# A change to a kernel

A Trainium2 kernel in raw Bass. Each change is traced through the code before it is run; then its result is given, and at the end why.

## The kernel

This version passes the check below. Parts that the changes do not touch are left out, as marked.

~~~python
from contextlib import ExitStack
import numpy as np
import concourse.bass as bass
from concourse import mybir
P = 128
F32 = mybir.dt.float32
F32R = mybir.dt.float32r
BF16 = mybir.dt.bfloat16
U32 = mybir.dt.uint32
I32 = mybir.dt.int32
ALU = mybir.AluOpType
ACT = mybir.ActivationFunctionType
AX = mybir.AxisListType
MIX = 0.6
EPS = 1e-5
def build(nc, x, ctx, g_xattn, g_ffn, mix_w, mix_b, wg, W, bias, out):
    B, S, H = x.shape
    D = ctx.shape[2]
    E = W.shape[0]
    N = B * S
    T = N // P
    K = H // P
    DC = D // P
    TB = S // P
    RING = 4
    assert (K, TB, DC) == (8, 8, 2) and T % RING == 0
    SLOTS = (N + E * (P - 1)) // P + 1
    assert SLOTS % RING == 0
    TAB = SLOTS + RING
    HALF = 512
    KH = K // 2
    G = 2 * K
    WP = 4
    NOBODY = 2 * N
    META = 4
    CG = 4
    NCG = T // CG
# ... lines 38 to 40 left out
    x1_rows = nc.dram_tensor("x1_rows", [N, H], F32, kind="Internal").ap()
    x1_t = x1_rows.rearrange("(b p c) h -> b c p h", b=B, c=TB)
    tok_rows = nc.dram_tensor("tok_rows", [N, META], F32, kind="Internal").ap()
    def tile_of(rows, t):
        return rows[bass.ds(t // TB, 1), bass.ds(t % TB, 1)].rearrange("b c p h -> (b c p) h")
    def group_of(rows, g):
        return rows[bass.ds(g // 2, 1), bass.ds(g % 2, 1)].rearrange("b a p h -> (b a p) h")
    w_blocks = W.rearrange("e (j p) h -> e j p h", p=P)
    st = ExitStack()
    with st:
        def sb(name, shape, dt=F32, where=st):
            return where.enter_context(nc.sbuf_tensor(name, shape, dt))
        def sem(name):
            return st.enter_context(nc.semaphore(name))
        ident = sb("ident", [P, P])
        w_raw = sb("w_raw", [P, K, H])
        bias_bc = sb("bias_bc", [P, 2, H])
        meta_gat = sb("meta_gat", [P, RING, META])
        slot_row = sb("slot_row", [P, TAB], U32)
        gather_row = sb("gather_row", [P, RING], U32)
        scatter_row = sb("scatter_row", [P, RING], U32)
        n_filled = sb("n_filled", [1, 1], I32)
        slot_tab = sb("slot_tab", [1, 2, TAB], I32)
        zone1 = ExitStack()
        with zone1:
            x_in = sb("x_in", [P, RING, H], F32, zone1)
            ctx_in = sb("ctx_in", [P, 2, CG * D], F32, zone1)
            ctx_tr = sb("ctx_tr", [P, CG, DC, P], F32, zone1)
            x1_tr = sb("x1_tr", [P, K, P], F32, zone1)
            zone1_end = nc.sbuf_base
        x_gat = sb("x_gat", [P, RING, H])
        xn = sb("xn", [P, H])
        xt_hi = sb("xt_hi", [P, K, P], F32R)
        xt_lo = sb("xt_lo", [P, K, P], F32R)
        res = sb("res", [P, 2, H])
        assert zone1_end <= nc.sbuf_base
        zone2 = ExitStack()
        with zone2:
            sb("even_weights", [P, 2, K, H], F32, zone2)
            tiles_zone = ExitStack()
            with tiles_zone:
                x1 = sb("x1", [P, RING, H], F32, tiles_zone)
                sig = sb("sig", [P, 2, H], F32, tiles_zone)
                sj = sb("sj", [P, 2, P, TB], F32, tiles_zone)
                tiles_end = nc.sbuf_base
            lane_hot = sb("lane_hot", [P, T, P], F32, zone2)
            slot_hot = sb("slot_hot", [P, T, TAB], F32, zone2)
            slot_val = sb("slot_val", [P, T, TAB], F32, zone2)
            sb("gap", [P, (tiles_end - nc.sbuf_base) // 4], F32, zone2)
            def sa(name, shape, dt=F32):
                return sb(name, shape, dt, zone2)
            ones = sa("ones", [P, P])
            ones_bf = sa("ones_bf", [P, P], BF16)
            rank_f = sa("rank_f", [P, P])
            rank_w = sa("rank_w", [P, P], BF16)
            wcol = sa("wcol", [P, 2 * DC])
            wj_bc = sa("wj_bc", [P, DC, P])
            gates = sa("gates", [P, 3])
            th = sa("th", [P, 2])
            c_sig = sa("c_sig", [P, 1])
            c_ln = sa("c_ln", [P, 1])
            half_b = sa("half_b", [P, 1])
            minus_half = sa("minus_half", [P, T])
            wg_sb = sa("wg_sb", [P, K, E])
            wg_mean = sa("wg_mean", [P, E])
            wg_c = sa("wg_c", [P, K, E])
            ln_raw = sa("ln_raw", [P, RING, 2, 6])
            ln_mv = sa("ln_mv", [P, RING, 2])
            ln_rs = sa("ln_rs", [P, RING, 4])
            ln_b = sa("ln_b", [P, RING])
            x1_raw = sa("x1_raw", [P, RING, 2, 6])
            si = sa("si", [P, T])
            mv_ring = sa("mv_ring", [P, RING, 2])
            x1_mv = sa("x1_mv", [P, T, 2])
            iota_lane = sa("iota_lane", [P, P])
            iota_slot = sa("iota_slot", [P, TAB])
            iota_full = sa("iota_full", [P, T])
            iota_pick = sa("iota_pick", [P, E])
            pick = sa("pick", [P, E, T])
            onehot = sa("onehot", [P, E, T], BF16)
            scaled = sa("scaled", [P, E, T])
            upto = sa("upto", [P, E, T])
            place = sa("place", [P, E, T])
            seg = sa("seg", [P, E, T])
            full = sa("full", [P, E, T])
            top = sa("top", [P, T])
            top_pick = sa("top_pick", [P, T])
            esum = sa("esum", [P, T])
            rstd = sa("rstd", [P, T])
            pos = sa("pos", [P, T], I32)
            slot = sa("slot", [P, T], I32)
            lane = sa("lane", [P, T], I32)
            row = sa("row", [P, T])
            tok = sa("tok", [P, T, META])
            n_slots = sa("n_slots", [P, E])
            slot_end = sa("slot_end", [P, E])
            slot_start = sa("slot_start", [P, E])
            first_slot = sa("first_slot", [1, E])
            cmp_a = sa("cmp_a", [1, TAB, E])
            cmp_b = sa("cmp_b", [1, TAB, E])
            tab_f = sa("tab_f", [1, 3, TAB])
            zone2_end = nc.sbuf_base
        wt = sb("wt", [P, 2, 2, K, H], F32R)
        assert zone2_end <= nc.sbuf_base
        bank = [st.enter_context(nc.psum_tensor(f"bank{i}", [P, HALF], F32)) for i in range(8)]
        out_ps = bank[0:2]
        xt_ps = bank[2:4]
        w_ps = bank[4:8]
        ctx_ps, sj_ps, si_ps, mean_ps, lg_ps = bank[0:2], bank[4], bank[5], bank[6], bank[7]
        rank_ps, total_ps = bank[0][:, 0:E * T], bank[0][:, E * T:2 * E * T]
        row_ps = bank[1]
        x_landed = [sem(f"x_landed{r}") for r in range(RING)]
        ctx_landed = [sem(f"ctx_landed{r}") for r in range(2)]
        x1_stored = [sem(f"x1_stored{r}") for r in range(RING)]
        w_landed = [sem(f"w_landed{j}") for j in range(K)]
        row_landed = [sem(f"row_landed{r}") for r in range(RING)]
        row_stored = [sem(f"row_stored{r}") for r in range(2)]
        meta_landed = [sem(f"meta_landed{r}") for r in range(RING)]
        gates_landed = sem("gates_landed")
        wcol_landed = sem("wcol_landed")
        wg_landed = sem("wg_landed")
        bias_landed = sem("bias_landed")
        tok_stored = sem("tok_stored")
        pool_step = sem("pool_step")
        dve_step = sem("dve_step")
        pool_passed = sem("pool_passed")
        dve_passed = sem("dve_passed")
        masks_ready = sem("masks_ready")
        tanh_ready = sem("tanh_ready")
        scales_ready = sem("scales_ready")
        wj_ready = sem("wj_ready")
        mean_ready = sem("mean_ready")
        wgc_ready = sem("wgc_ready")
        ctx_turned = sem("ctx_turned")
        ctx_copied = sem("ctx_copied")
        sj_summed = sem("sj_summed")
        sj_ready = sem("sj_ready")
        sig_ready = sem("sig_ready")
        raw_ready = sem("raw_ready")
        mv_ready = sem("mv_ready")
        lin_ready = sem("lin_ready")
        x1_ready = sem("x1_ready")
        raw1_ready = sem("raw1_ready")
        mv1_ready = sem("mv1_ready")
        mv_kept = sem("mv_kept")
        x1_turned = sem("x1_turned")
        x1_copied = sem("x1_copied")
        logits_ready = sem("logits_ready")
        iotas_ready = sem("iotas_ready")
        onehot_ready = sem("onehot_ready")
        less_max = sem("less_max")
        rstd_ready = sem("rstd_ready")
        scaled_ready = sem("scaled_ready")
        exp_ready = sem("exp_ready")
        gate_ready = sem("gate_ready")
        ranks_ready = sem("ranks_ready")
        slots_ready = sem("slots_ready")
        hot_ready = sem("hot_ready")
        rows_summed = sem("rows_summed")
        rows_ready = sem("rows_ready")
        slots_told = sem("slots_told")
        w_turned = sem("w_turned")
        w_hi_ready = sem("w_hi_ready")
        w_lo_ready = sem("w_lo_ready")
        xn_ready = sem("xn_ready")
        xt_turned = [sem(f"xt_turned{g}") for g in range(2)]
# ... lines 207 to 213 left out
        LAST = T // RING - 1
        CTX_LOOPS = NCG - 2
        Q = T // 4
        W0_FIRST, W0_SECOND = 2, 4
        @block.sync
        def _(sp):
# ... lines 220 to 223 left out
            sp.dma_start(gates[:, 2:3], mix_b.unsqueeze(0).to_broadcast([P, 1])).then_inc(gates_landed, 16)
            with nc.allow_non_contiguous_dma(reason="512 weights, once, as columns"):
                sp.dma_start(wcol[:, :], mix_w.rearrange("a (c p) -> p (a c)", p=P)).then_inc(wcol_landed, 16)
            for r in range(RING):
# ... lines 228 to 230 left out
            sp.dma_start(ctx_in[:, 0, :], group_of(ctx_t, 2)).then_inc(ctx_landed[0], 16)
            def tiles(i, ctx_par=None, more_x=True):
                for r in range(RING):
                    t = RING * i + r
                    sp.wait_ge(x1_ready, t + 1)
                    if more_x:
                        sp.dma_start(x_in[:, r, :], tile_of(x_t, t + RING)).then_inc(x_landed[r], 16)
                    sp.dma_start(tile_of(x1_t, t), x1[:, r, :]).then_inc(x1_stored[r], 16)
                    if r == 0 and ctx_par is not None:
                        sp.wait_ge(ctx_turned, i + 2)
                        sp.dma_start(ctx_in[:, ctx_par, :], group_of(ctx_t, i + 3)).then_inc(ctx_landed[ctx_par], 16)
                    if isinstance(i, int) and i >= LAST - 1:
                        j = RING * (i - LAST + 1) + r
                        sp.dma_start(w_raw[:, j, :], w_blocks[0, j]).then_inc(w_landed[j], 16)
# ... lines 245 to 255 left out
            def load_weights(e):
                for j in range(K):
                    sp.wait_ge(w_turned, G * (e - 1) + 2 * j + 2)
                    sp.dma_start(w_raw[:, j, :], w_blocks[e, j]).then_inc(w_landed[j], 16)
            def load_bias(e):
                sp.wait_ge(w_lo_ready, G * e + 1)
                sp.dma_start(bias_bc[:, bass.ds(e % 2, 1), :].rearrange("p a h -> p (a h)"),
                             bias[bass.ds(e, 1), :].to_broadcast([P, H])).then_inc(bias_landed, 16)
            load_weights(1)
            with sp.Fori(1, E - 1) as e:
# ... lines 266 to 269 left out
        def _(pool):
            steps = [0]
            def link(ins):
                steps[0] += 1
                ins.then_inc(pool_step, 1)
                pool.wait_ge(pool_step, steps[0])
# ... lines 276 to 282 left out
            link(nc.gpsimd.affine_select(out=rank_f[:, :], in_=ones[:, :], compare_op=ALU.is_gt, fill=0.0,
                                         base=0, pattern=[[1, P]], channel_multiplier=-1))
            nc.gpsimd.tensor_scalar(rank_w[:, :], rank_f[:, :], -1.0, None, ALU.add).then_inc(masks_ready, 1)
            pool.wait_ge(scales_ready, 1)
            def settled(done, value):
                pool.wait_ge(done, value)
                pool.sem_inc(pool_passed, 1)
            def linear(t, r):
                first = steps[0] + 5 * t
                settled(mv_ready, t + 1)
                nc.gpsimd.tensor_scalar(ln_rs[:, r, 0:1], ln_mv[:, r, 1:2], EPS, None, ALU.add).then_inc(pool_step, 1)
                settled(pool_step, first + 1)
                nc.gpsimd.tensor_tensor(ln_rs[:, r, 1:2], ln_rs[:, r, 0:1], minus_half[:, 0:1],
# ... lines 296 to 299 left out
                settled(pool_step, first + 3)
                nc.gpsimd.tensor_scalar(ln_rs[:, r, 3:4], ln_rs[:, r, 2:3], 1.0, None, ALU.add).then_inc(pool_step, 1)
                nc.gpsimd.tensor_scalar(ln_b[:, r:r + 1], ln_mv[:, r, 0:1], ln_rs[:, r, 2:3], -1.0,
                                        ALU.mult, ALU.mult).then_inc(pool_step, 1)
# ... lines 304 to 314 left out
            nc.gpsimd.iota(row[:, :].rearrange("p (b c) -> p b c", c=TB), [[S, B], [1, TB]], base=-NOBODY,
                           channel_multiplier=TB, allow_small_or_imprecise_dtypes=True).then_inc(iotas_ready, 1)
            with pool.Fori(0, T // RING) as i:
                for r in range(RING):
# ... lines 319 to 324 left out
            link(nc.gpsimd.tensor_tensor(tok[:, :, 2], x1_mv[:, :, 0], rstd[:, :], ALU.mult))
            nc.gpsimd.tensor_scalar(tok[:, :, 2], tok[:, :, 2], -1.0, None, ALU.mult).then_inc(rstd_ready, 1)
            pool.wait_ge(less_max, 1)
            nc.gpsimd.tensor_tensor(scaled[:, :, :], scaled[:, :, :], rstd[:, :].unsqueeze(1).to_broadcast([P, E, T]),
# ... lines 329 to 337 left out
            def gather(t, r, nth):
                nc.gpsimd.tensor_copy(gather_row[:, r:r + 1], slot_row[:, bass.ds(t, 1)]).then_inc(pool_step, 1)
                settled(pool_step, base + nth + 1)
                nc.gpsimd.indirect_dma_start(
                    out=x_gat[:, r, :], out_offset=None, in_=x1_rows,
                    in_offset=bass.IndirectOffsetOnAxis(ap=gather_row[:, r:r + 1], axis=0),
                    bounds_check=N - 1, oob_is_err=False).then_inc(row_landed[r], 16)
                nc.gpsimd.indirect_dma_start(
                    out=meta_gat[:, r, :], out_offset=None, in_=tok_rows,
                    in_offset=bass.IndirectOffsetOnAxis(ap=gather_row[:, r:r + 1], axis=0),
                    bounds_check=N - 1, oob_is_err=False).then_inc(meta_landed[r], 16)
            def scatter(t, r, nth):
                nc.gpsimd.tensor_copy(scatter_row[:, r:r + 1], slot_row[:, bass.ds(t, 1)]).then_inc(pool_step, 1)
                settled(pool_step, base + nth + 1)
                nc.gpsimd.indirect_dma_start(
                    out=out_rows, out_offset=bass.IndirectOffsetOnAxis(ap=scatter_row[:, r:r + 1], axis=0),
                    in_=res[:, r % 2, :], in_offset=None,
                    bounds_check=N - 1, oob_is_err=False).then_inc(row_stored[r % 2], 16)
            AHEAD = RING - 1
            for r in range(AHEAD):
                gather(r, r, r)
            pool.wait_ge(slots_told, 1)
            with pool.Fori(0, SLOTS // RING) as i:
                for r in range(RING):
                    t = RING * i + r
                    kind = pool.value_load(slot_tab[0:1, 0, bass.ds(t, 1)], min_val=0, max_val=2)
                    with pool.If(kind > 0):
                        settled(res_ready[1], t)
                        gather(t + AHEAD, (r + AHEAD) % RING, AHEAD + 2 * t)
                        pool.wait_ge(res_ready[0], t + 1)
                        settled(res_ready[1], t + 1)
                        scatter(t, r, AHEAD + 2 * t + 1)
                    with pool.Else():
                        pool.nop()
            filled = pool.value_load(n_filled[0:1, 0:1], min_val=E, max_val=SLOTS - 1)
# ... lines 373 to 375 left out
        def _(act):
            act.wait_ge(gates_landed, 48)
            nc.scalar.activation(th[:, :], gates[:, 0:2], ACT.Tanh).then_inc(tanh_ready, 1)
            def ctx_copy(g):
                act.wait_ge(ctx_turned, g + 1)
                for b in range(2):
                    last = nc.scalar.activation(
                        ctx_tr[:, 2 * b:2 * b + 2, :, :].rearrange("p c d n -> p (c d n)"), ctx_ps[b][:, :], ACT.Copy)
                last.then_inc(ctx_copied, 1)
            def sj_copy(g):
                act.wait_ge(sj_summed, g + 1)
                nc.scalar.activation(
                    sj[:, bass.ds((g // 2) % 2, 1), :, bass.ds(CG * (g % 2), CG)].rearrange("p a n c -> p c (a n)"),
                    sj_ps[:, :].rearrange("p (c n) -> p c n", c=CG), ACT.Identity, bias=half_b[:, 0:1])
                nc.scalar.activation(si[:, bass.ds(CG * g, CG)], si_ps[:, 0:CG], ACT.Identity,
                                     bias=half_b[:, 0:1]).then_inc(sj_ready, 1)
            def sigmoid(t, r):
                act.wait_ge(sj_ready, 2 * (t // TB) + 2)
                nc.scalar.activation(
                    sig[:, r % 2, :], sj[:, bass.ds((t // TB) % 2, 1), :, :].rearrange("p a n c -> p (a n c)"),
                    ACT.Sigmoid, bias=si[:, bass.ds(t, 1)]).then_inc(sig_ready, 1)
            act.wait_ge(scales_ready, 1)
            for g in range(2):
                ctx_copy(g)
                sj_copy(g)
            sigmoid(0, 0)
            def tiles(i, more_ctx, last=False):
                for r in range(RING):
                    t = RING * i + r
                    if more_ctx and r == 0:
                        ctx_copy(i + 2)
                    if not (last and r == RING - 1):
                        act.wait_ge(x1_ready, t)
                        sigmoid(t + 1, (r + 1) % RING)
                    if more_ctx and r == 1:
                        sj_copy(i + 2)
                    for g in range(2):
                        act.wait_ge(x1_turned, 2 * t + g + 1)
                        nc.scalar.activation(x1_tr[:, KH * g:KH * (g + 1), :].rearrange("p k n -> p (k n)"),
                                             xt_ps[g][:, :], ACT.Copy).then_inc(x1_copied, 1)
            with act.Fori(0, CTX_LOOPS) as i:
                tiles(i, True)
            for i in range(CTX_LOOPS, LAST):
                tiles(i, False)
            tiles(LAST, False, last=True)
            def cut_high(e, g, par):
                act.wait_ge(w_turned, G * e + g + 1)
                j, kh = g // 2, g % 2
                nc.scalar.activation(
                    wt[:, bass.ds(par, 1), 0, KH * kh:KH * (kh + 1), P * j:P * (j + 1)]
                    .rearrange("p a k o -> p (a k) o"),
                    w_ps[g % WP][:, :].rearrange("p (k o) -> p k o", k=KH), ACT.Copy).then_inc(w_hi_ready, 1)
            def normalise(t, r):
                act.wait_ge(row_landed[r], 16 * ((t - r) // RING + 1))
                act.wait_ge(meta_landed[r], 16 * ((t - r) // RING + 1))
                nc.scalar.activation(xn[:, :], x_gat[:, r, :], ACT.Identity,
                                     bias=meta_gat[:, r, 2:3], scale=meta_gat[:, r, 1:2]).then_inc(xn_ready, 1)
            def xt_high(t, g, first=False):
                act.wait_ge(xt_turned[g], t + 1)
                if not first:
                    act.wait_ge(xt_used if g == 0 else sum_ready[1], t)
                nc.scalar.activation(xt_hi[:, KH * g:KH * (g + 1), :].rearrange("p k n -> p (k n)"),
                                     xt_ps[g][:, :], ACT.Copy).then_inc(xt_hi_ready[g], 1)
            for g in range(WP):
                cut_high(0, g, 0)
            act.wait_ge(scaled_ready, 1)
            nc.scalar.activation(scaled[:, :, :], scaled[:, :, :], ACT.Exp).then_inc(exp_ready, 1)
            for g in range(WP, 12):
# ... lines 444 to 447 left out
            for g in range(2):
                xt_high(0, g, first=True)
            act.wait_ge(slots_told, 1)
            with act.Fori(0, SLOTS // RING) as i:
                for r in range(RING):
                    t = RING * i + r
                    kind = act.value_load(slot_tab[0:1, 0, bass.ds(t, 1)], min_val=0, max_val=2)
                    with act.If(kind > 1):
                        e = act.value_load(slot_tab[0:1, 1, bass.ds(t, 1)], min_val=0, max_val=E - 1)
                        par = act.snap((e + 1) % 2)
                        normalise(t + 1, (r + 1) % RING)
                        for g in range(12):
                            cut_high(e + 1, g, par)
                        xt_high(t + 1, 0)
                        for g in range(12, G):
                            cut_high(e + 1, g, par)
                        xt_high(t + 1, 1)
                    with act.Else():
                        with act.If(kind > 0):
                            normalise(t + 1, (r + 1) % RING)
# ... lines 468 to 473 left out
        def _(dve):
            steps = [0]
            def link(ins):
                steps[0] += 1
                ins.then_inc(dve_step, 1)
                dve.wait_ge(dve_step, steps[0])
            dve.wait_ge(tanh_ready, 1)
            nc.vector.tensor_scalar(c_sig[:, :], th[:, 0:1], MIX, None, ALU.mult)
            nc.vector.tensor_scalar(c_ln[:, :], th[:, 0:1], 1.0 - MIX, None, ALU.mult)
            nc.vector.tensor_scalar(half_b[:, :], gates[:, 2:3], 0.5, None, ALU.mult).then_inc(scales_ready, 1)
            dve.wait_ge(wcol_landed, 16)
            for c in range(DC):
                last = nc.vector.tensor_copy(wj_bc[:, c, :], wcol[:, DC + c:DC + c + 1].to_broadcast([P, P]))
            last.then_inc(wj_ready, 1)
            dve.wait_ge(mean_ready, 1)
            link(nc.vector.tensor_reduce(wg_mean[:, :], mean_ps[:, 0:K * E].rearrange("p (k e) -> p e k", k=K),
# ... lines 490 to 494 left out
            def settled(done, value):
                dve.wait_ge(done, value)
                dve.sem_inc(dve_passed, 1)
            def stats(t, r):
                dve.wait_ge(x_landed[r], 16 * ((t - r) // RING + 1))
                nc.vector.bn_stats(ln_raw[:, r, 0, :], x_in[:, r, 0:HALF])
                nc.vector.bn_stats(ln_raw[:, r, 1, :], x_in[:, r, HALF:H]).then_inc(raw_ready, 1)
            def moments(t, r):
                settled(raw_ready, t + 1)
                nc.vector.bn_aggr(ln_mv[:, r, :], ln_raw[:, r, :, :].rearrange("p a b -> p (a b)")).then_inc(mv_ready, 1)
            def tiles(i, last=False):
                for r in range(RING):
                    t = RING * i + r
                    ahead = not (last and r >= RING - 2)
                    dve.wait_ge(sig_ready, t + 1)
                    dve.wait_ge(lin_ready, t + 1)
                    dve.wait_ge(x1_stored[r], 16 * ((t - r) // RING))
                    nc.vector.scalar_tensor_tensor(out=x1[:, r, :], in0=sig[:, r % 2, :], scalar=c_sig[:, 0:1],
                                                   in1=x_in[:, r, :], op0=ALU.mult, op1=ALU.add).then_inc(x1_ready, 1)
                    if ahead:
                        stats(t + 2, (r + 2) % RING)
                    dve.wait_ge(x1_ready, t + 1)
                    nc.vector.bn_stats(x1_raw[:, r, 0, :], x1[:, r, 0:HALF])
                    nc.vector.bn_stats(x1_raw[:, r, 1, :], x1[:, r, HALF:H]).then_inc(raw1_ready, 1)
                    if ahead:
                        moments(t + 2, (r + 2) % RING)
                    settled(raw1_ready, t + 1)
                    nc.vector.bn_aggr(mv_ring[:, r, :],
                                      x1_raw[:, r, :, :].rearrange("p a b -> p (a b)")).then_inc(mv1_ready, 1)
                dve.wait_ge(mv1_ready, RING * i + RING)
                nc.vector.tensor_copy(x1_mv[:, bass.ds(RING * i, RING), :], mv_ring[:, :, :]).then_inc(mv_kept, 1)
            for t in range(2):
                stats(t, t)
                moments(t, t)
            with dve.Fori(0, LAST) as i:
                tiles(i)
            tiles(LAST, last=True)
            def cut_low(e, g, par):
                dve.wait_ge(w_hi_ready, G * e + g + 1)
                j, kh = g // 2, g % 2
                where = wt[:, bass.ds(par, 1), :, KH * kh:KH * (kh + 1), P * j:P * (j + 1)]
                nc.vector.tensor_tensor(where[:, :, 1].rearrange("p a k o -> p (a k) o"),
                                        w_ps[g % WP][:, :].rearrange("p (k o) -> p k o", k=KH),
                                        where[:, :, 0].rearrange("p a k o -> p (a k) o").bitcast(F32),
                                        ALU.subtract).then_inc(w_lo_ready, 1)
            def mark(ins):
                steps[0] += 1
                ins.then_inc(dve_step, 1)
                return steps[0]
            def after(step):
                dve.wait_ge(dve_step, step)
            def by_token(ap):
                return ap.rearrange("p e t -> p t e")
            def per_token(ap):
                return ap.unsqueeze(1).to_broadcast([P, E, T])
            products = lg_ps[:, 0:E * T].rearrange("p (e t) -> p e t", e=E)
            link(nc.vector.memset(seg[:, :, :], 1.0))
            link(nc.vector.memset(seg[:, :, 0:1], 0.0))
            dve.wait_ge(logits_ready, T)
            link(nc.vector.reduce_max(top[:, :], by_token(products), AX.X))
            link(nc.vector.tensor_tensor(pick[:, :, :], products, per_token(top[:, :]), ALU.is_equal))
            dve.wait_ge(iotas_ready, 1)
            link(nc.vector.tensor_tensor(pick[:, :, :], pick[:, :, :],
                                         iota_pick[:, :].unsqueeze(2).to_broadcast([P, E, T]), ALU.mult))
            link(nc.vector.reduce_max(top_pick[:, :], by_token(pick[:, :, :]), AX.X))
            nc.vector.tensor_tensor(onehot[:, :, :], pick[:, :, :], per_token(top_pick[:, :]),
                                    ALU.is_equal).then_inc(onehot_ready, 1)
            nc.vector.tensor_tensor(scaled[:, :, :], products, per_token(top[:, :]), ALU.subtract).then_inc(less_max, 1)
            for g in range(W0_FIRST):
                cut_low(0, g, 0)
            dve.wait_ge(ranks_ready, 1)
            link(nc.vector.tensor_tensor_scan(upto[:, :, :].rearrange("p e t -> p (e t)"),
                                              seg[:, :, :].rearrange("p e t -> p (e t)"),
                                              total_ps, 0.0, ALU.mult, ALU.add))
            counted = mark(nc.vector.tensor_tensor(full[:, :, :], upto[:, :, T - 1:T].to_broadcast([P, E, T]),
                                                   iota_full[:, :].unsqueeze(1).to_broadcast([P, E, T]), ALU.is_gt))
            placed = mark(nc.vector.tensor_tensor(place[:, :, :], upto[:, :, :],
# ... lines 572 to 580 left out
            link(nc.vector.tensor_tensor(place[:, :, :], place[:, :, :], onehot[:, :, :], ALU.mult))
            with nc.allow_low_precision("whole numbers below 2**13"):
                link(nc.vector.reduce_sum(pos[:, :], by_token(place[:, :, :]), AX.X))
            for r in range(RING):
                dve.wait_ge(x1_stored[r], 16 * (T // RING))
            link(nc.vector.tensor_scalar(slot[:, :], pos[:, :], 7, None, ALU.arith_shift_right))
            nc.vector.tensor_scalar(lane[:, :], pos[:, :], P - 1, None, ALU.bitwise_and).then_inc(slots_ready, 1)
            dve.wait_ge(exp_ready, 1)
            link(nc.vector.reduce_sum(esum[:, :], by_token(scaled[:, :, :]), AX.X))
            link(nc.vector.reciprocal(esum[:, :], esum[:, :]))
            dve.wait_ge(rstd_ready, 1)
            nc.vector.tensor_scalar(tok[:, :, 0], esum[:, :], th[:, 1:2], None, ALU.mult).then_inc(gate_ready, 1)
            link(nc.vector.tensor_tensor(slot_hot[:, :, :], iota_slot[:, :].unsqueeze(1).to_broadcast([P, T, TAB]),
                                         slot[:, :].unsqueeze(2).to_broadcast([P, T, TAB]), ALU.is_equal))
# ... lines 595 to 619 left out
            link(nc.vector.reduce_sum(tab_f[:, 0, :], cmp_a[:, :, :], AX.X))
            nc.vector.tensor_scalar(slot_tab[:, 1, :], tab_f[:, 0, :], -1.0, None, ALU.add).then_inc(slots_told, 1)
            def xt_low(t, g):
                dve.wait_ge(xt_hi_ready[g], t + 1)
                nc.vector.tensor_tensor(xt_lo[:, KH * g:KH * (g + 1), :].rearrange("p k n -> p (k n)"),
                                        xt_ps[g][:, :],
                                        xt_hi[:, KH * g:KH * (g + 1), :].rearrange("p k n -> p (k n)").bitcast(F32),
                                        ALU.subtract).then_inc(xt_ready[g], 1)
            def finish(i, r, t, h, par):
                cols = slice(HALF * h, HALF * (h + 1))
                if h == 0:
                    dve.wait_ge(row_stored[r % 2], 32 * i + 16 * (r // 2))
                dve.wait_ge(sum_ready[h], t + 1)
                nc.vector.tensor_tensor(res[:, r % 2, cols], out_ps[h][:, :],
                                        bias_bc[:, bass.ds(par, 1), cols].rearrange("p a o -> p (a o)"),
                                        ALU.add).then_inc(biased, 1)
                dve.wait_ge(biased, 2 * t + h + 1)
                nc.vector.scalar_tensor_tensor(out=res[:, r % 2, cols], in0=res[:, r % 2, cols],
                                               scalar=meta_gat[:, r, 0:1], in1=x_gat[:, r, cols],
                                               op0=ALU.mult, op1=ALU.add).then_inc(res_ready[h], 1)
            for g in range(W0_SECOND, G):
                cut_low(0, g, 0)
            for g in range(2):
                xt_low(0, g)
            with dve.Fori(0, SLOTS // RING) as i:
                for r in range(RING):
                    t = RING * i + r
                    kind = dve.value_load(slot_tab[0:1, 0, bass.ds(t, 1)], min_val=0, max_val=2)
                    e = dve.value_load(slot_tab[0:1, 1, bass.ds(t, 1)], min_val=0, max_val=E - 1)
                    par = dve.snap(e % 2)
                    with dve.If(kind > 1):
                        nxt = dve.snap((e + 1) % 2)
                        dve.wait_ge(bias_landed, 16 * e + 16)
                        for g in range(8):
                            cut_low(e + 1, g, nxt)
                        finish(i, r, t, 0, par)
                        for g in range(8, 12):
                            cut_low(e + 1, g, nxt)
# ... lines 658 to 660 left out
                        xt_low(t + 1, 1)
                        finish(i, r, t, 1, par)
                    with dve.Else():
                        with dve.If(kind > 0):
                            dve.wait_ge(bias_landed, 16 * e + 16)
                            finish(i, r, t, 0, par)
                            for g in range(2):
                                xt_low(t + 1, g)
                            finish(i, r, t, 1, par)
                        with dve.Else():
                            dve.nop()
                        dve.nop()
        @block.tensor
        def _(pe):
            pe.wait_ge(masks_ready, 1)
            pe.wait_ge(wg_landed, 16)
            nc.tensor.matmul(mean_ps[:, 0:K * E], ones[:, :], wg_sb[:, :, :].rearrange("p k e -> p (k e)"),
                             start=True, stop=True).then_inc(mean_ready, 1)
            pe.wait_ge(wj_ready, 1)
            def turn_context(g, par):
                pe.wait_ge(ctx_landed[par], 16 * ((g - par) // 2 + 1))
                for c in range(CG):
                    for d in range(DC):
                        last = nc.tensor.transpose(ctx_ps[c // 2][:, P * (2 * (c % 2) + d):P * (2 * (c % 2) + d + 1)],
                                                   ctx_in[:, par, D * c + P * d:D * c + P * (d + 1)], ident[:, :])
                last.then_inc(ctx_turned, 1)
            def sum_context(g):
                pe.wait_ge(ctx_copied, g + 1)
                for d in range(DC):
                    nc.tensor.matmul(sj_ps[:, :].rearrange("p (c n) -> p c n", c=CG), wj_bc[:, d, :],
                                     ctx_tr[:, :, d, :], start=(d == 0), stop=(d == DC - 1))
                for c in range(CG):
                    for d in range(DC):
                        last = nc.tensor.matmul(si_ps[:, c:c + 1], ctx_tr[:, c, d, :], wcol[:, d:d + 1],
                                                start=(d == 0), stop=(d == DC - 1))
                last.then_inc(sj_summed, 1)
            for g in range(2):
                turn_context(g, g)
                pe.wait_ge(sj_ready, g)
                sum_context(g)
            pe.wait_ge(wgc_ready, 1)
            def tiles(i, ctx_par=None):
                for r in range(RING):
                    t = RING * i + r
                    if ctx_par is not None and r == 0:
                        turn_context(i + 2, ctx_par)
                    if ctx_par is not None and r == 1:
                        pe.wait_ge(sj_ready, i + 2)
                        sum_context(i + 2)
                    pe.wait_ge(x1_ready, t + 1)
                    for g in range(2):
                        for k in range(KH):
                            last = nc.tensor.transpose(xt_ps[g][:, P * k:P * (k + 1)],
                                                       x1[:, r, P * (KH * g + k):P * (KH * g + k + 1)], ident[:, :])
                        last.then_inc(x1_turned, 1)
                    pe.wait_ge(x1_copied, 2 * t + 2)
                    for k in range(K):
                        last = nc.tensor.matmul(
                            lg_ps[:, 0:E * T].rearrange("p (e t) -> p e t", e=E)[:, :, bass.ds(t, 1)]
                            .rearrange("p e a -> p (e a)"),
                            x1_tr[:, k, :], wg_c[:, k, :], start=(k == 0), stop=(k == K - 1))
                    last.then_inc(logits_ready, 1)
            with pe.Fori(0, CTX_LOOPS // 2) as ii:
                tiles(2 * ii, 0)
                tiles(2 * ii + 1, 1)
            for i in range(CTX_LOOPS, LAST + 1):
                tiles(i)
            def weight_group(e, g):
                j, kh = g // 2, g % 2
                if kh == 0:
                    pe.wait_ge(w_landed[j], 16 * e + 16)
                for k in range(KH):
                    c = KH * kh + k
                    last = nc.tensor.transpose(w_ps[g % WP][:, P * k:P * (k + 1)], w_raw[:, j, P * c:P * (c + 1)],
                                               ident[:, :])
                last.then_inc(w_turned, 1)
            def weight_groups(low, high):
                for g in range(low, high):
                    if g >= WP:
                        pe.wait_ge(w_lo_ready, g - WP + 1)
                    weight_group(0, g)
            pe.wait_ge(sj_ready, NCG)
            weight_groups(0, WP - 1)
            pe.wait_ge(onehot_ready, 1)
            hot = onehot[:, :, :].rearrange("p e t -> p (e t)")
            nc.tensor.matmul(rank_ps, rank_w[:, :], hot, start=True, stop=True)
            nc.tensor.matmul(total_ps, ones_bf[:, :], hot, start=True, stop=True).then_inc(ranks_ready, 1)
            pe.wait_ge(less_max, 1)
            weight_groups(WP - 1, WP + W0_FIRST)
            for q in range(4):
                pe.wait_ge(hot_ready, q + 1)
                for t in range(Q * q, Q * (q + 1)):
                    last = nc.tensor.matmul(row_ps[:, 0:TAB], lane_hot[:, t, :], slot_val[:, t, :],
                                            start=(t == 0), stop=(t == T - 1))
            last.then_inc(rows_summed, 1)
            weight_groups(WP + W0_FIRST, G)
            def turn(t):
                pe.wait_ge(xn_ready, t + 1)
                for g in range(2):
                    for k in range(KH):
                        last = nc.tensor.transpose(xt_ps[g][:, P * k:P * (k + 1)],
                                                   xn[:, P * (KH * g + k):P * (KH * g + k + 1)], ident[:, :])
                    last.then_inc(xt_turned[g], 1)
            def multiply(t, e, par, prepare):
                pe.wait_ge(w_lo_ready, G * e + G)
                for h in range(2):
# ... lines 767 to 769 left out
                    for k in range(K):
                        if h == 0 and k % KH == 0:
                            pe.wait_ge(xt_ready[k // KH], t + 1)
                        for n, (xs, part) in enumerate(((xt_hi, 0), (xt_hi, 1), (xt_lo, 0))):
                            last = nc.tensor.matmul(
                                out_ps[h][:, :], xs[:, k, :],
                                wt[:, bass.ds(par, 1), part, k, HALF * h:HALF * (h + 1)]
                                .rearrange("p a o -> p (a o)"),
                                start=(k == 0 and n == 0), stop=(k == K - 1 and n == 2))
                        if k == K - 1:
                            last.then_inc(sum_ready[h], 1)
                        if h == 1 and k == KH - 1:
                            last.then_inc(xt_used, 1)
                        if prepare:
                            g = K * h + k
# ... lines 785 to 800 left out
def kernel(**inputs):
# ... lines 802 to 806 left out
    for name in names:
        a = np.ascontiguousarray(inputs[name])
        arrays[f"in_{name}"] = a
        args.append(nc.dram_tensor(f"in_{name}", a.shape, mybir.dt.from_np(a.dtype), kind="ExternalInput").ap())
    shape = inputs["x"].shape
    args.append(nc.dram_tensor("out_x", shape, F32, kind="ExternalOutput").ap())
# ... lines 813 to 816 left out
~~~

## The check

Each version is built for the chip and then run in the instruction-level simulator with its race detector on. The run must end, and the outputs must be finite and agree with the reference within bounds. A version can fail by a data race, a semaphore race, a deadlock, NaN or inf, wrong values, a read of memory that it has not written, or a refusal by the build. The simulator fills memory that was never written with NaN and refuses most reads of bytes that still belong to an earlier tile.

## Change 1, to the kernel above

~~~diff
--- before.py
+++ after.py
@@ -66,7 +66,7 @@
             x_in = sb("x_in", [P, RING, H], F32, zone1)
             ctx_in = sb("ctx_in", [P, 2, CG * D], F32, zone1)
             ctx_tr = sb("ctx_tr", [P, CG, DC, P], F32, zone1)
-            x1_tr = sb("x1_tr", [P, K, P], F32, zone1)
+            x1_tr = sb("x1_tr", [P, 2, K, P], F32, zone1)
             zone1_end = nc.sbuf_base
         x_gat = sb("x_gat", [P, RING, H])
         xn = sb("xn", [P, H])
@@ -110,6 +110,7 @@
             ln_b = sa("ln_b", [P, RING])
             x1_raw = sa("x1_raw", [P, RING, 2, 6])
             si = sa("si", [P, T])
+            lgt = sa("lgt", [E, 2, RING, P])
             mv_ring = sa("mv_ring", [P, RING, 2])
             x1_mv = sa("x1_mv", [P, T, 2])
             iota_lane = sa("iota_lane", [P, P])
@@ -146,7 +147,7 @@
         out_ps = bank[0:2]
         xt_ps = bank[2:4]
         w_ps = bank[4:8]
-        ctx_ps, sj_ps, si_ps, mean_ps, lg_ps = bank[0:2], bank[4], bank[5], bank[6], bank[7]
+        ctx_ps, sj_ps, lgt_ps, si_ps, mean_ps, lg_ps = bank[0:2], bank[4], bank[5], bank[6], bank[5], bank[7]
         rank_ps, total_ps = bank[0][:, 0:E * T], bank[0][:, E * T:2 * E * T]
         row_ps = bank[1]
         x_landed = [sem(f"x_landed{r}") for r in range(RING)]
@@ -185,6 +186,8 @@
         mv_kept = sem("mv_kept")
         x1_turned = sem("x1_turned")
         x1_copied = sem("x1_copied")
+        lgt_summed = sem("lgt_summed")
+        lgt_copied = sem("lgt_copied")
         logits_ready = sem("logits_ready")
         iotas_ready = sem("iotas_ready")
         onehot_ready = sem("onehot_ready")
@@ -399,25 +402,33 @@
                 ctx_copy(g)
                 sj_copy(g)
             sigmoid(0, 0)
-            def tiles(i, more_ctx, last=False):
+            def lgt_copy(i):
+                act.wait_ge(lgt_summed, RING * i + RING)
+                nc.scalar.activation(lgt[:, bass.ds(i % 2, 1), :, :].rearrange("e a t n -> e (a t n)"),
+                                     lgt_ps[0:E, :], ACT.Copy).then_inc(lgt_copied, 1)
+            def tiles(i, more_ctx, first=False, last=False):
                 for r in range(RING):
                     t = RING * i + r
-                    if more_ctx and r == 0:
-                        ctx_copy(i + 2)
+                    if more_ctx and r == 3:
+                        sj_copy(i + 2)
                     if not (last and r == RING - 1):
                         act.wait_ge(x1_ready, t)
                         sigmoid(t + 1, (r + 1) % RING)
+                    if r == 0 and not first:
+                        lgt_copy(i - 1)
                     if more_ctx and r == 1:
-                        sj_copy(i + 2)
+                        ctx_copy(i + 2)
                     for g in range(2):
                         act.wait_ge(x1_turned, 2 * t + g + 1)
-                        nc.scalar.activation(x1_tr[:, KH * g:KH * (g + 1), :].rearrange("p k n -> p (k n)"),
+                        nc.scalar.activation(x1_tr[:, r % 2, KH * g:KH * (g + 1), :].rearrange("p k n -> p (k n)"),
                                              xt_ps[g][:, :], ACT.Copy).then_inc(x1_copied, 1)
-            with act.Fori(0, CTX_LOOPS) as i:
+            tiles(0, True, first=True)
+            with act.Fori(1, CTX_LOOPS) as i:
                 tiles(i, True)
             for i in range(CTX_LOOPS, LAST):
                 tiles(i, False)
             tiles(LAST, False, last=True)
+            lgt_copy(LAST)
             def cut_high(e, g, par):
                 act.wait_ge(w_turned, G * e + g + 1)
                 j, kh = g // 2, g % 2
@@ -550,7 +561,7 @@
             products = lg_ps[:, 0:E * T].rearrange("p (e t) -> p e t", e=E)
             link(nc.vector.memset(seg[:, :, :], 1.0))
             link(nc.vector.memset(seg[:, :, 0:1], 0.0))
-            dve.wait_ge(logits_ready, T)
+            dve.wait_ge(logits_ready, T // RING)
             link(nc.vector.reduce_max(top[:, :], by_token(products), AX.X))
             link(nc.vector.tensor_tensor(pick[:, :, :], products, per_token(top[:, :]), ALU.is_equal))
             dve.wait_ge(iotas_ready, 1)
@@ -684,11 +695,12 @@
                         last = nc.tensor.transpose(ctx_ps[c // 2][:, P * (2 * (c % 2) + d):P * (2 * (c % 2) + d + 1)],
                                                    ctx_in[:, par, D * c + P * d:D * c + P * (d + 1)], ident[:, :])
                 last.then_inc(ctx_turned, 1)
-            def sum_context(g):
+            def sum_sj(g):
                 pe.wait_ge(ctx_copied, g + 1)
                 for d in range(DC):
                     nc.tensor.matmul(sj_ps[:, :].rearrange("p (c n) -> p c n", c=CG), wj_bc[:, d, :],
                                      ctx_tr[:, :, d, :], start=(d == 0), stop=(d == DC - 1))
+            def sum_si(g):
                 for c in range(CG):
                     for d in range(DC):
                         last = nc.tensor.matmul(si_ps[:, c:c + 1], ctx_tr[:, c, d, :], wcol[:, d:d + 1],
@@ -697,34 +709,51 @@
             for g in range(2):
                 turn_context(g, g)
                 pe.wait_ge(sj_ready, g)
-                sum_context(g)
+                sum_sj(g)
+                sum_si(g)
             pe.wait_ge(wgc_ready, 1)
-            def tiles(i, ctx_par=None):
+            def router_by_token(i, par):
+                pe.wait_ge(lgt_copied, i + 1)
+                for r in range(RING):
+                    last = nc.tensor.matmul(
+                        lg_ps[:, 0:E * T].rearrange("p (e t) -> p e t", e=E)[:, :, bass.ds(RING * i + r, 1)]
+                        .rearrange("p e a -> p (e a)"),
+                        lgt[:, par, r, :], ident[0:E, 0:E], start=True, stop=True)
+                last.then_inc(logits_ready, 1)
+            def tiles(i, par, more_ctx=True, first=False):
                 for r in range(RING):
                     t = RING * i + r
-                    if ctx_par is not None and r == 0:
-                        turn_context(i + 2, ctx_par)
-                    if ctx_par is not None and r == 1:
-                        pe.wait_ge(sj_ready, i + 2)
-                        sum_context(i + 2)
                     pe.wait_ge(x1_ready, t + 1)
                     for g in range(2):
                         for k in range(KH):
                             last = nc.tensor.transpose(xt_ps[g][:, P * k:P * (k + 1)],
                                                        x1[:, r, P * (KH * g + k):P * (KH * g + k + 1)], ident[:, :])
                         last.then_inc(x1_turned, 1)
+                    if more_ctx:
+                        if r == 0:
+                            turn_context(i + 2, par)
+                        if r == 1:
+                            pe.wait_ge(sj_ready, i + 2)
+                            sum_sj(i + 2)
+                        if r == 2:
+                            sum_si(i + 2)
+                    if r == 3 and not first:
+                        router_by_token(i - 1, 1 - par)
+                    if r == 0 and not first:
+                        pe.wait_ge(lgt_copied, i)
                     pe.wait_ge(x1_copied, 2 * t + 2)
                     for k in range(K):
-                        last = nc.tensor.matmul(
-                            lg_ps[:, 0:E * T].rearrange("p (e t) -> p e t", e=E)[:, :, bass.ds(t, 1)]
-                            .rearrange("p e a -> p (e a)"),
-                            x1_tr[:, k, :], wg_c[:, k, :], start=(k == 0), stop=(k == K - 1))
-                    last.then_inc(logits_ready, 1)
-            with pe.Fori(0, CTX_LOOPS // 2) as ii:
+                        last = nc.tensor.matmul(lgt_ps[0:E, P * r:P * (r + 1)], wg_c[:, k, :], x1_tr[:, r % 2, k, :],
+                                                start=(k == 0), stop=(k == K - 1))
+                    last.then_inc(lgt_summed, 1)
+            tiles(0, 0, first=True)
+            tiles(1, 1)
+            with pe.Fori(1, CTX_LOOPS // 2) as ii:
                 tiles(2 * ii, 0)
                 tiles(2 * ii + 1, 1)
             for i in range(CTX_LOOPS, LAST + 1):
-                tiles(i)
+                tiles(i, i % 2, more_ctx=False)
+            router_by_token(LAST, LAST % 2)
             def weight_group(e, g):
                 j, kh = g // 2, g % 2
                 if kh == 0:
@@ -740,6 +769,7 @@
                         pe.wait_ge(w_lo_ready, g - WP + 1)
                     weight_group(0, g)
             pe.wait_ge(sj_ready, NCG)
+            pe.wait_ge(lgt_copied, T // RING)
             weight_groups(0, WP - 1)
             pe.wait_ge(onehot_ready, 1)
             hot = onehot[:, :, :].rearrange("p e t -> p (e t)")
~~~

### Trace

**Step 1, the hunks in order.**
- `x1_tr` gains a leading 2 in zone1.
- `lgt` `[E, 2, RING, P]` is added in zone2.
- Banks: `lgt_ps` is bank 5, `si_ps` moves 5→6, `mean_ps` moves 6→5.
- Semaphores `lgt_summed` and `lgt_copied` are new.
- ACT: `lgt_copy` is new, `ctx_copy` moves r=0→1, `sj_copy` moves r=1→3, `x1_tr` is indexed by `r % 2`, tile group 0 is peeled, and a final `lgt_copy(LAST)` is added.
- DVE: the `logits_ready` wait becomes `T // RING`.
- PE: `sum_context` splits into `sum_sj` and `sum_si`. Router products go transposed to `lgt_ps`, and `router_by_token` turns them into `lg_ps`. Context work moves behind the x1 transposes. Groups 0 and 1 are peeled, and a wait on `lgt_copied` precedes the weights.

**Step 2, zone1 space.** `assert zone1_end <= nc.sbuf_base` is tight, so bytes are needed. H=1024 and D=256 give x_in 16384 + ctx_in 8192 + ctx_tr 4096 + x1_tr 8192 = 36864. The other side is x_gat 16384 + xn 4096 + xt_hi 4096 + xt_lo 4096 + res 8192 = 36864. Equality satisfies `<=`. `x1_tr` now lies exactly over `res`, which DVE first writes after `sum_ready`, long after the last router matmul on PE.

**Step 3, zone2 space.** `lgt` costs 2·4·128·4 = 4096 bytes. B and E are not printed. Two rank regions in one bank need E·T ≤ 256, and T=32, E=8 fits the "below 2**13" remark, so those are used. TAB is then 44. After even_weights (65536) and the tile area padded to 32768, the `sa` buffers come to about 21 KB including `lgt`, against 32768 left under `wt`. There is wide room. `lgt` lies in the odd weight half, first written for expert 1 in the main loop, far behind the router.

**Step 4, operand shapes.** The product is `matmul(lgt_ps[0:E, P*r:P*(r+1)], wg_c[:, k, :], x1_tr[:, r % 2, k, :])`. Stationary [128, E] and moving [128, 128] give output [E, 128], 512 columns over four r in one bank. The turn takes stationary `lgt[:, par, r, :]` [E, 128] and moving `ident[0:E, 0:E]`, giving [128, E] in the strided column view for tile RING·i+r. That is the old location of each logit. Both sources start at partition 0, PSUM is read by ACT, and all is fp32. The identity product keeps the values.

**Step 5, accumulation bits.** Does `start` for r=1 spoil r=0 in bank 5? Group r=0 finishes all eight k before r=1 opens. The Trainium skill's PSUM page says the first matmul clears bits over the whole bank and not data, so finished columns survive. Bank 7 holds single-matmul groups only, and bank 6 closes each column before the next.

**Step 6, bank 5 shared by mean and lgt.** PE writes `mean_ps` at the start and DVE reads it after `mean_ready`. The first lgt matmul comes behind `pe.wait_ge(wgc_ready, 1)`. The increment of `wgc_ready` is in left-out lines, but the printed name `wg_c` derives from `wg_mean`. In between, PE touches banks 0, 1, 4 and 6, never 5. `si_ps` in bank 6 has no other user until the weights.

**Step 7, lgt handshake.**
- Group 0: PE runs r=0..3 and `lgt_summed` reaches 4.
- Group 1, r=0: ACT issues sigmoid(5), then `lgt_copy(0)` waits for 4 and makes `lgt_copied` 1. PE transposes tile 4, turns context 3, waits `lgt_copied` 1, then overwrites bank 5.
- At r=3 `router_by_token(0, 0)` waits for 1 and reads parity 0, which `lgt_copy(0)` wrote.
- Group 4 in the loop: ACT copies group 3 into parity 1 at `lgt_summed` 16, and PE calls `router_by_token(3, 1)`.
- Group 7: it routes 6 with parity 0. Then ACT runs `lgt_copy(7)` at 32, and PE routes 7 with parity 1.

Could `lgt_copy(i)` overwrite a parity still being read by `router_by_token(i-2)`? That router call sits before the r=3 matmuls of group i-1 in the PE stream, and the TensorE page states that matmuls complete in program order. Its completion is therefore implied by `lgt_summed` 4i, already waited for.

**Step 8, logits count.** Routers run for groups 0..6 inside the tiles and for 7 afterwards, eight increments. DVE waits for `T // RING` = 8, so reads of bank 7 begin after its last write. The weight transpose into bank 7 still waits for `less_max`.

**Step 9, context pipeline.** Take group i.
- PE r=0 runs `turn_context(i+2)` into banks 0 and 1. The earlier copy of i+1 finished, since `sum_sj(i+1)` waited `ctx_copied` i+2.
- ACT r=1 runs `ctx_copy(i+2)` over the single `ctx_tr`. Its last reader `sum_si(i+1)` finished before ACT's `sj_copy(i+1)` at r=3 of group i-1.
- PE r=1 waits `sj_ready` i+2, so banks 4 and 6 are both free. `sum_si` at r=2 raises `sj_summed` to i+3, and ACT r=3 copies.

For i=0, `sj_ready` is 2 from the prologue. For i=5, group 7 is copied and `sj_ready` reaches 8, which is NCG.

**Step 10, does `sigmoid` get its data after the later `sj_copy`?** At i=1, r=3, sigmoid(8) needs `sj_ready` 2·1+2 = 4. `sj_copy(3)` directly before it brings 4. At i=5, sigmoid(24) needs 8, and `sj_copy(7)` gives 8. The write lands in the other sj half from the one used for group i, and sigmoids that read this half two blocks ago are complete by then, since ACT has waited for `x1_ready`, which DVE raises after its wait on `sig_ready`.

**Step 11, cycles.** ACT r=3 waits for PE's r=2 `sum_si`, which needs tile 4i+2 in x1, hence sigmoid(4i+2), issued at ACT r=1. PE r=1 waits for `ctx_copied` i+3; ACT issues that copy at r=1 before waiting on `x1_turned`, and it needs only PE's r=0 work. PE r=0 waits for `lgt_copied`; ACT's copy needs only the previous group's matmuls. SP's wait on `ctx_turned` i+2 concerns group i+1, turned at PE group i-1. None of these closes a loop.

**Step 12, x1 buffers.** PE's `x1_copied` 2t+2 wait still precedes the next transposes into banks 2 and 3. ACT's write to `x1_tr` half r%2 waits for `x1_turned` of tile t, behind the matmuls of t-1 and t-2. DVE reuses `x1[:, r]` after `sig_ready` t+1; sigmoid(t) follows ACT's copies for t-2, so PE's transposes of t-4 are over.

**Step 13, the tail.** Weight groups 0..2 write banks 4, 5 and 6 after `sj_ready` 8 and `lgt_copied` 8, so ACT's last reads are done. Rank sums in bank 0 follow the last context copy. The left-out parts of `kernel`, `linear` and `multiply` are not altered by the change.

**Step 14, weighing.** No fault was found. The riskiest new access is PE's overwrite of bank 5 at r=0 while ACT may be reading it, and `pe.wait_ge(lgt_copied, i)` closes that. The tightest build item is zone1's equality. The forecast is a pass, with some residue for the loop-variable expression `(i - 1) % 2` and unseen dimensions.

Verdict before the run: it passes the check (chance of passing: 90 in 100).

### Result

The version passed the check.

## Why change 1 passed

A near version deadlocked:

~~~text
DeadlockException: Deadlock detected!
simulate(): machine quiescent with 37 timeline(s) still parked — deadlock:
  Core 0: ACT waits for an instruction of its own.
  The program has branches, so an instruction said to be still to come may never run.
  Core 0: ACT is stuck at I-5792 (FusedRegOps, just before kernel.py:397): sj_ready (Sem146) is 3 and must be >= 4. ACT I-1186 (Activation, kernel.py:393) would add 1, but comes 6 instructions after this wait, on the same engine.
  Core 0: SP is stuck at I-5726 (FusedRegOps, just befor
~~~

From that version to this one:

~~~diff
--- before.py
+++ after.py
@@ -410,4 +410,6 @@
                 for r in range(RING):
                     t = RING * i + r
+                    if more_ctx and r == 3:
+                        sj_copy(i + 2)
                     if not (last and r == RING - 1):
                         act.wait_ge(x1_ready, t)
@@ -417,6 +419,4 @@
                     if more_ctx and r == 1:
                         ctx_copy(i + 2)
-                    if more_ctx and r == 3:
-                        sj_copy(i + 2)
                     for g in range(2):
                         act.wait_ge(x1_turned, 2 * t + g + 1)
~~~

The easiest place to break is the order inside ACT's `tiles` at `r == 3`. There `sigmoid(t + 1, ...)` starts the next group, and every second group also starts a new block of TB = 8 tiles. With i = 1, t + 1 is 8, so `act.wait_ge(sj_ready, 2 * (t // TB) + 2)` asks for 4. Two increments come from the prologue, the third from `sj_copy(2)` and the fourth only from `sj_copy(3)`, which this same trip issues. In the passing version `if more_ctx and r == 3: sj_copy(i + 2)` stands before the sigmoid, so the count is 4.

The near version had that call after `ctx_copy`, behind the sigmoid. Its message shows this: `sj_ready` is 3 and must be >= 4, and the activation that would add 1 comes 6 instructions later on the same engine. The deciding rule comes from the code and the message: a wait in an engine's stream cannot be met by a later instruction of that stream.

The early copy closes no new cycle. It needs PE's `sum_si` at r = 2, which depends on tile 4i + 2, whose sigmoid ACT issued at r = 1.

The bank 5 handshake holds too: `pe.wait_ge(lgt_copied, i)` precedes the first overwrite, and PE's in-order matmuls (the Trainium skill's TensorE page) protect the `lgt` halves.

On a chip. No chip run of this version is shown, and a pass in the simulator leaves that open.

The trace in hindsight. The forecast was right. Step 10 decided it: sigmoid(8) needs 4, and "`sj_copy(3)` directly before it brings 4", which is exactly the count that the near version missed. Step 11 added that this earlier wait closes no loop. Step 3 assumed T=32 and E=8, and step 6 inferred the place of the `wgc_ready` increment from left-out lines. The pass settles for the simulator the doubts over zone1's equality, the expression `(i - 1) % 2` and the unseen dimensions.

To carry over. When a pipelined copy is moved to a later trip of an unrolled loop, recount on the last tile of a group which wait of the same engine needs its increment, and check that the copy is issued before that wait.
